# A change to a kernel

A Trainium2 kernel in Tile for eight cores. Each change is traced through the code before it is run; then its result is given, and at the end why.

## The inputs

From the reference program:

~~~python
kernel_name = 'mk_adaln_attn_ffn_d1_seqx_r8_5ad9c4'
~~~

The reference program's inputs, by name, type and shape, before any split over the cores:

~~~text
x: bfloat16 [128, 32, 256]
cond_2048: bfloat16 [128, 256]
L0_cond_rms_weight: bfloat16 [256]
L0_cond_Wk: bfloat16 [256, 256]
L0_cond_Wo: bfloat16 [256, 256]
L0_cond_ln_gamma: bfloat16 [256]
L0_cond_ln_beta: bfloat16 [256]
L0_attn_W_attn: bfloat16 [256, 768]
L0_attn_b_attn: bfloat16 [768]
L0_attn_W_proj: bfloat16 [256, 256]
L0_attn_b_proj: bfloat16 [256]
L0_cond2_W_ih: bfloat16 [256, 768]
L0_cond2_W_hh: bfloat16 [256, 768]
L0_cond2_b_ih: bfloat16 [768]
L0_cond2_b_hh: bfloat16 [768]
L0_ffn_weight: bfloat16 [256, 256]
L0_ffn_scale_weight: bfloat16 [256]
L0_ffn_bias: bfloat16 [256]
~~~

## The kernel

This version passes the check below.

~~~python
import numpy as np
import ml_dtypes
from concourse import bass, mybir
BF = mybir.dt.bfloat16
F32 = mybir.dt.float32
AF = mybir.ActivationFunctionType
OP = mybir.AluOpType
AX = mybir.AxisListType
ROUNDS = [(0, 16), (16, 16)]
CHUNKS = [(0, 8), (8, 8), (16, 8), (24, 4), (28, 1), (29, 2), (31, 1)]
def input_shard_spec():
    return {"x": (("core_a", "core_b", "hbm"), None, None)}
def _pack(d):
    off, arrs, o = {}, [], 0
    for k, a in d.items():
        a = np.asarray(a, dtype=np.float32)
        off[k] = (o, a.shape[1])
        arrs.append(a)
        o += a.shape[1]
    return off, np.concatenate(arrs, axis=1)
def _consts():
    p = np.arange(128)[:, None]
    c = np.arange(512)[None, :]
    c32, c128 = c[:, :32], c[:, :128]
    first = {"BS": (p // 4 == c32), "I128": (p == c128)}
    key, m = p % 32, 2.0 ** (-(8.0 / 32) * 1)
    val = np.where(key <= c32, (key - c32) * m, -30000.0).astype(np.float32)
    hi = val.astype(ml_dtypes.bfloat16).astype(np.float32)
    sel = np.zeros((128, 4))
    sel[0, 0] = sel[0, 2] = sel[1, 2] = sel[0, 3] = 1.0
    sel[1, 1] = sel[1, 3] = 0.5
    second = {
        "TM": (p // 8 == c // 32),
        "I32R": (p % 32 == c128 % 32),
        "I32X": (p % 32 == c // 16),
        "G4": (p // 32 == c128 // 32),
        "ONE32": (p // 32 == c32 // 8),
        "BB": np.where(p < 32, hi, np.where((p < 64) & (key <= c32), val - hi, 0.0)),
        "SEL": sel,
        "FQ": (p // 64 == c32 // 16) & (p % 16 == c32 % 16),
    }
    f = {
        "GM": (p // 8 == c128 // 8),
        "MS": (p % 8 == c[:, :8]),
        "MH": np.where((p // 8) % 4 == c[:, :4], 8.0 ** -0.5, 0.0),
        "MR": (p // 32 == c[:, :4]),
        "MJ": ((p // 16) % 4 == c[:, :4]),
        "EPS": np.full((128, 1), 1e-6),
    }
    (o1, a1), (o2, a2), (o3, a3) = _pack(first), _pack(second), _pack(f)
    return o1, a1.astype(ml_dtypes.bfloat16), o2, a2.astype(ml_dtypes.bfloat16), o3, a3
def kernel(tc, ins, outs):
    nc = tc.nc
    out = outs[0]
    x, cond = ins["x"], ins["cond_2048"]
    o1, a1, o2, a2, o3, a3 = _consts()
    c1_d = nc.inline_tensor(a1, name="c_first")
    c2_d = nc.inline_tensor(a2, name="c_second")
    cf_d = nc.inline_tensor(a3, name="c_f32")
    ET = mybir.EngineType
    with (
        tc.sbuf_pool(name="w", bufs=1) as W,
        tc.sbuf_pool(name="st", bufs=2) as ST,
        tc.psum_pool(name="ps", bufs=1) as PS,
        tc.manual_schedule(engines={ET.PE, ET.Activation, ET.DVE, ET.Pool}),
    ):
        def bank(i, shape=(128, 512), dt=F32):
            return PS.tile(list(shape), dt, tag="b%d" % i, name="b%d" % i)
        def mm(o, l, r, start, stop=True, tp=None):
            nc.tensor.matmul(o, l, r, start=start, stop=stop, skip_group_check=True, tile_position=tp)
        xt = W.tile([128, 4, 256], BF, name="xt")
        c1 = W.tile([128, a1.shape[1]], BF, name="c1")
        c2 = W.tile([128, a2.shape[1]], BF, name="c2")
        cf = W.tile([128, a3.shape[1]], F32, name="cf")
        wk = W.tile([128, 2, 256], BF, name="wk")
        wo = W.tile([128, 2, 256], BF, name="wo")
        watt = W.tile([128, 2, 768], BF, name="watt")
        wproj = W.tile([128, 2, 256], BF, name="wproj")
        wih = W.tile([128, 2, 768], BF, name="wih")
        whh = W.tile([128, 2, 768], BF, name="whh")
        wff = W.tile([128, 2, 256], BF, name="wff")
        wrow = W.tile([2, 128], BF, name="wrow")
        qrow = W.tile([2, 128], BF, name="qrow")
        vrow = W.tile([14, 128], BF, name="vrow")
        brow = W.tile([128, 768], BF, name="brow")
        frow = W.tile([128, 256], BF, name="frow")
        h0r = W.tile([16, 256], BF, name="h0r")
        def wview(n):
            return ins[n].rearrange("(k p) n -> p k n", p=128)
        def rows(n):
            return ins[n].rearrange("(n p) -> n p", p=128)
        def row(n):
            return ins[n].rearrange("(o n) -> o n", o=1)
        zt = W.tile([128, 512], BF, name="zt")
        nc.vector.memset(zt[:], 0.0)
        nc.sync.dma_start(out=xt[:], in_=x.rearrange("(g b) t e -> (b t) g e", g=4))
        nc.scalar.dma_start(out=c1[:], in_=c1_d[:, :])
        nc.sync.dma_start(out=wk[:], in_=wview("L0_cond_Wk"))
        nc.gpsimd.dma_start(out=wrow[:], in_=rows("L0_cond_rms_weight"))
        nc.gpsimd.dma_start(out=qrow[:], in_=cond[1:2, :].rearrange("o (n p) -> (o n) p", p=128))
        nc.sync.dma_start(out=cf[:], in_=cf_d[:, :])
        nc.scalar.preload_act_table_set("natural_log_exp_and_others")
        nc.sync.dma_start(out=wo[:], in_=wview("L0_cond_Wo"))
        nc.sync.dma_start(out=c2[:], in_=c2_d[:, :])
        nc.sync.dma_start(out=watt[:], in_=wview("L0_attn_W_attn"))
        for i, (n, k) in enumerate((("L0_cond_ln_gamma", 2), ("L0_cond_ln_beta", 2), ("L0_attn_b_attn", 6),
                                    ("L0_attn_b_proj", 2), ("L0_ffn_scale_weight", 2))):
            o = (0, 2, 4, 10, 12)[i]
            nc.gpsimd.dma_start(out=vrow[o:o + k, :], in_=rows(n))
        nc.vector.memset(brow[:, 0:384], 0.0)
        nc.vector.memset(brow[:, 384:768], 0.0)
        nc.vector.memset(frow[:], 0.0)
        RR = [W.tile([128, 32], F32, name="R%d" % i) for i in range(4)]
        for r in RR:
            nc.vector.memset(r[:], 0.0)
        nc.sync.dma_start(out=wproj[:], in_=wview("L0_attn_W_proj"))
        nc.sync.dma_start(out=wih[:], in_=wview("L0_cond2_W_ih"))
        nc.sync.dma_start(out=whh[:], in_=wview("L0_cond2_W_hh"))
        nc.gpsimd.dma_start(out=wff[:], in_=wview("L0_ffn_weight"))
        nc.sync.dma_start(out=brow[0:1, :], in_=row("L0_cond2_b_ih"))
        nc.sync.dma_start(out=brow[1:2, :], in_=row("L0_cond2_b_hh"))
        nc.sync.dma_start(out=frow[0:1, :], in_=row("L0_ffn_bias"))
        pid = nc.sync.partition_id()
        nc.sync.dma_start(out=h0r[:], in_=cond[bass.ds(pid * 16, 16), :])
        def C(k):
            src, (o, n) = (c1, o1[k]) if k in o1 else (c2, o2[k])
            return src[:, o:o + n]
        def Cf(k):
            o, n = o3[k]
            return cf[:, o:o + n]
        I128 = C("I128")
        wb = bank(3)
        def warm(n, cols=512):
            for _ in range(n):
                mm(wb[:, 0:cols], zt[:, 0:128], zt[:, 0:cols], start=True)
        whq = W.tile([128, 2, 768], BF, name="whq")
        whn = W.tile([128, 2, 768], BF, name="whn")
        wfs = W.tile([128, 2, 256], BF, name="wfs")
        for dst, gate, f in ((whq, 0, 0.25), (whq, 1, 0.5), (whq, 2, 0.125), (whn, 0, -0.5), (whn, 2, -0.25)):
            gs = slice(gate * 256, gate * 256 + 256)
            nc.gpsimd.tensor_scalar(dst[:, :, gs], whh[:, :, gs], f, 1.0, op0=OP.mult, op1=OP.mult)
        warm(99, 32)
        brp = [bank(kk) for kk in range(2)]
        for kk in range(2):
            for g in range(4):
                mm(brp[kk][:, g * 32: g * 32 + 32],
                   xt[:, g, kk * 128:(kk + 1) * 128], C("BS"), start=(g == 0))
        brT = W.tile([128, 2, 128], BF, name="brT")
        nc.vector.tensor_copy(brT[:, 0, :], brp[0][:, 0:128])
        nc.scalar.copy(brT[:, 1, :], brp[1][:, 0:128])
        wkT = W.tile([128, 2, 256], BF, name="wkT")
        woT = W.tile([128, 2, 256], BF, name="woT")
        def transpose_w(src, tags):
            tps = [bank(tag, (128, 1024), BF) for tag in tags]
            for hk in range(2):
                for ok in range(2):
                    nc.tensor.transpose(tps[hk][:, ok * 128: ok * 128 + 128],
                                        src[:, ok, hk * 128:(hk + 1) * 128], I128)
            return tps
        tpw = transpose_w(wk, (7, 6))
        nc.vector.tensor_copy(wkT[:, 0, :], tpw[0][:, 0:256])
        nc.scalar.copy(wkT[:, 1, :], tpw[1][:, 0:256])
        wqr = W.tile([2, 128], BF, name="wqr")
        nc.vector.tensor_mul(wqr[:], wrow[:], qrow[:])
        kp = bank(1)
        for kk in range(2):
            mm(kp[:, 0:256], brT[:, kk, :], wkT[:, kk, :], start=(kk == 0))
        sq = W.tile([128, 256], BF, name="sq")
        ssq = W.tile([128, 1], F32, name="ssq")
        nc.scalar.activation(sq[:], kp[:, 0:256], AF.Square, accum_out=ssq[:])
        wqp = bank(5, (128, 1024), BF)
        nc.tensor.transpose(wqp[:, 0:2], wqr[:], I128[:2, :2])
        wq = W.tile([128, 2], BF, name="wq")
        nc.vector.tensor_copy(wq[:], wqp[:, 0:2])
        vv = bank(5)
        for hk in range(2):
            for ok in range(2):
                mm(vv[:, hk:hk + 1], wk[:, ok, hk * 128:(hk + 1) * 128], wq[:, ok:ok + 1],
                   start=(hk == 0 and ok == 0))
        vvs = W.tile([128, 2], BF, name="vvs")
        nc.vector.tensor_copy(vvs[:], vv[:, 0:2])
        for kk in range(2):
            mm(vv[:, 8:9], brT[:, kk, :], vvs[:, kk:kk + 1], start=False)
        tpo = transpose_w(wo, (4, 0))
        num = W.tile([128, 1], F32, name="num")
        nc.vector.tensor_copy(num[:], vv[:, 8:9])
        lr = W.tile([128, 1], F32, name="lr")
        rr = W.tile([128, 1], F32, name="rr")
        nc.scalar.activation(lr[:], ssq[:], AF.Ln, scale=1.0 / 256, bias=Cf("EPS"))
        nc.scalar.activation(rr[:], lr[:], AF.Exp, scale=-0.5)
        sr = W.tile([128, 8], F32, name="sr")
        nc.vector.tensor_scalar(sr[:], Cf("MS"), rr[:], num[:], op0=OP.mult, op1=OP.mult)
        sc = W.tile([128, 1], F32, name="sc")
        nc.vector.tensor_mul(sc[:], rr[:], num[:])
        nc.scalar.copy(woT[:, 0, :], tpo[0][:, 0:256])
        nc.vector.tensor_copy(woT[:, 1, :], tpo[1][:, 0:256])
        sp = bank(1)
        mm(sp[:, 0:8], Cf("GM"), sr[:], start=True)
        bwp = bank(2)
        for kk in range(2):
            mm(bwp[:, 0:256], brT[:, kk, :], woT[:, kk, :], start=(kk == 0))
        nm = W.tile([128, 1], F32, name="nm")
        nc.vector.tensor_reduce(nm[:], sp[:, 0:8], axis=AX.X, op=OP.max, negate=True)
        ee = W.tile([128, 8], F32, name="ee")
        den = W.tile([128, 1], F32, name="den")
        es = W.tile([128, 1], F32, name="es")
        nc.scalar.activation(ee[:], sp[:, 0:8], AF.Exp, bias=nm[:], accum_out=den[:])
        nc.scalar.activation(es[:], sc[:], AF.Exp, bias=nm[:])
        brWo = W.tile([128, 256], BF, name="brWo")
        nc.vector.tensor_copy(brWo[:], bwp[:, 0:256])
        xp = [bank(4 + g) for g in range(4)]
        for g in range(4):
            mm(xp[g][:, 0:256], I128, xt[:, g, :], start=True)
        rden = W.tile([128, 1], F32, name="rden")
        nc.vector.reciprocal(rden[:], den[:])
        brWoS = W.tile([128, 256], BF, name="brWoS")
        nc.vector.tensor_scalar(brWoS[:], brWo[:], es[:], rden[:], op0=OP.mult, op1=OP.mult)
        TM = C("TM")
        mv = W.tile([128, 4, 2], F32, name="mv")
        bs = W.tile([128, 4, 6], F32, name="bs")
        lv = W.tile([128, 4], F32, name="lv")
        rs = W.tile([128, 4], F32, name="rs")
        nmr = W.tile([128, 4], F32, name="nmr")
        xh = W.tile([128, 4, 256], BF, name="xh")
        for g in range(4):
            mm(xp[g][:, 0:256], TM[:, g * 128:(g + 1) * 128], brWoS[:], start=False)
        vp = bank(2, (128, 1024), BF)
        nc.tensor.transpose(vp[:, 0:14], vrow[:], I128[:14, :14])
        warm(4)
        def rstd(p):
            s = slice(2 * p, 2 * p + 2)
            nc.scalar.activation(lv[:, s], mv[:, s, 1], AF.Ln, bias=Cf("EPS"))
            nc.scalar.activation(rs[:, s], lv[:, s], AF.Exp, scale=-0.5)
        def nmr_dve(g):
            s = slice(g, g + 1)
            nc.vector.scalar_tensor_tensor(nmr[:, s], mv[:, g, 0:1], -1.0, rs[:, s], op0=OP.mult, op1=OP.mult)
        def xh_act(g):
            s = slice(g, g + 1)
            nc.scalar.activation(xh[:, g, :], xp[g][:, 0:256], AF.Identity, bias=nmr[:, s], scale=rs[:, s])
        def xh_dve(g):
            s = slice(g, g + 1)
            nc.vector.tensor_scalar(xh[:, g, :], xp[g][:, 0:256], mv[:, g, 0:1], rs[:, s], op0=OP.subtract, op1=OP.mult)
        tpk = {}
        def xh_tr(g):
            h, o = g // 2, (g % 2) * 128
            for kk in range(2):
                if (h, kk) not in tpk:
                    tpk[h, kk] = bank(2 * h + kk, (128, 1024), BF)
                nc.tensor.transpose(tpk[h, kk][:, o:o + 128], xh[:, g, kk * 128:(kk + 1) * 128], I128)
        x1T = W.tile([128, 2, 512], BF, name="x1T")
        vc = W.tile([128, 14], F32, name="vc")
        gam, bet = vc[:, 0:2], vc[:, 2:4]
        def x1_half(h):
            cs = slice(h * 256, h * 256 + 256)
            nc.scalar.activation(x1T[:, 0, cs], tpk[h, 0][:, 0:256], AF.Identity, bias=bet[:, 0:1], scale=gam[:, 0:1])
            nc.vector.tensor_scalar(x1T[:, 1, cs], tpk[h, 1][:, 0:256], gam[:, 1:2], bet[:, 1:2], op0=OP.mult, op1=OP.add)
        def bst(g):
            nc.vector.bn_stats(bs[:, g, :], xp[g][:, 0:256])
        def bag(g):
            nc.vector.bn_aggr(mv[:, g, :], bs[:, g, :])
        bv = W.tile([128, 2], BF, name="bv")
        bp = W.tile([128, 2], F32, name="bp")
        bst(0)
        bst(1)
        bag(0)
        nc.vector.tensor_copy(vc[:], vp[:, 0:14])
        bag(1)
        rstd(0)
        bst(2)
        bst(3)
        nc.vector.tensor_copy(bv[:], vc[:, 8:10])
        nmr_dve(0)
        bag(2)
        bag(3)
        xh_act(0)
        xh_dve(1)
        misc = bank(2)
        for ok in range(2):
            for ik in range(2):
                mm(misc[:, ok:ok + 1], wproj[:, ik, ok * 128:ok * 128 + 128], bv[:, ik:ik + 1],
                   start=(ok == 0 and ik == 0))
        xh_tr(0)
        xh_tr(1)
        rstd(1)
        nc.vector.tensor_add(bp[:], misc[:, 0:2], vc[:, 10:12])
        nmr_dve(3)
        xh_dve(2)
        xh_act(3)
        x1_half(0)
        xh_tr(2)
        xh_tr(3)
        x1_half(1)
        qT = W.tile([128, 2, 512], BF, name="qT")
        kT = W.tile([128, 2, 512], BF, name="kT")
        kbd = W.tile([128, 2, 16, 4, 32], BF, name="kbd")
        pk = [bank(4 + hf) for hf in range(2)]
        pq = [bank(6 + hf) for hf in range(2)]
        def qk_mm(dst, off, hf, h):
            cs = slice(h * 256, h * 256 + 256)
            for kk in range(2):
                mm(dst[hf][:, cs], watt[:, kk, off + hf * 128: off + 128 + hf * 128], x1T[:, kk, cs],
                   start=(kk == 0 and h == 0))
        for h in range(2):
            qk_mm(pk, 256, 0, h)
            qk_mm(pq, 0, 0, h)
        for d, o in ((pk, 256), (pq, 0)):
            for h in range(2):
                qk_mm(d, o, 1, h)
        h0 = W.tile([128, 2, 16], BF, name="h0")
        h0q = W.tile([128, 2, 16], BF, name="h0q")
        nc.scalar.activation(kT[:, 0, :], pk[0][:], AF.Identity, bias=vc[:, 6:7])
        nc.vector.tensor_scalar(qT[:, 0, :], pq[0][:], vc[:, 4:5], None, op0=OP.add)
        nc.scalar.activation(kT[:, 1, :], pk[1][:], AF.Identity, bias=vc[:, 7:8])
        nc.scalar.activation(qT[:, 1, :], pq[1][:], AF.Identity, bias=vc[:, 5:6])
        def h0_mm(bk):
            hp = bank(bk, (128, 1024), BF)
            for kk in range(2):
                nc.tensor.transpose(hp[:, kk * 16:kk * 16 + 16], h0r[:, kk * 128:(kk + 1) * 128], I128[:16, :16])
            return hp
        def h0_e(hp):
            v = hp[:, 0:32].rearrange("p (k b) -> p k b", k=2)
            nc.scalar.activation(h0[:], v, AF.Copy, scale=2.0)
            nc.scalar.activation(h0q[:], v, AF.Copy, scale=4.0)
        def kexp(hf, h, eng):
            src = kT[:, hf, :].rearrange("p (b k) -> p b k", k=32)
            if eng == "p":
                nc.gpsimd.tensor_scalar(kbd[:, hf, :, h, :], src, Cf("MH")[:, h:h + 1], 1.0, op0=OP.mult, op1=OP.mult)
            else:
                nc.vector.tensor_scalar(kbd[:, hf, :, h, :], src, Cf("MH")[:, h:h + 1], None, op0=OP.mult)
        qx = [W.tile([128, 32, 4, nq], BF, name="qx%d" % r) for r, (q0, nq) in enumerate(ROUNDS)]
        def qexp(r, hfs=(0, 1), eng="v", js=range(4)):
            q0, nq = ROUNDS[r]
            lo, hi = hfs[0] * 16, hfs[-1] * 16 + 16
            for j in js:
                src = qT[:].rearrange("p f (b q) -> p (f b) q", q=32)[:, lo:hi, q0:q0 + nq]
                if eng == "s":
                    nc.scalar.activation(qx[r][:, lo:hi, j, :], src, AF.Copy, scale=Cf("MR")[:, j:j + 1])
                else:
                    nc.vector.tensor_scalar(qx[r][:, lo:hi, j, :], src, Cf("MR")[:, j:j + 1], None, op0=OP.mult)
        for h in range(4):
            kexp(0, h, "v" if h < 3 else "p")
        qexp(0, (0,))
        kexp(1, 2, "p")
        kexp(1, 3, "p")
        kexp(1, 0, "v")
        kexp(1, 1, "v")
        qexp(0, (1,), js=(0,))
        vcm = W.tile([128, 1024], BF, name="vcm")
        vbd = W.tile([128, 128, 4, 8], BF, name="vbd")
        def v_proj(g):
            pv = bank(2 + g)
            for bb in range(8):
                b = g * 8 + bb
                for kk in range(2):
                    for r in range(4):
                        wv = watt[:, kk, 512:768].rearrange("p (j h d) -> p j h d", h=4, d=8)[:, :, r, :]
                        mm(pv[32 * r:32 * r + 32, bb * 64:bb * 64 + 64],
                           x1T[:, kk, b * 32:b * 32 + 32], wv, start=(bb == 0 and kk == 0), tp=(0, 32 * r))
            return pv
        def v_evac(g, pv):
            nc.scalar.copy(vcm[:, g * 512:(g + 1) * 512], pv[:])
        def vmask(g, r, eng):
            src = vcm[:, g * 512:(g + 1) * 512].rearrange("p (u d) -> p u d", d=8)
            dst = vbd[:, g * 64:(g + 1) * 64, r, :]
            if eng == "s":
                nc.scalar.activation(dst, src, AF.Copy, scale=Cf("MR")[:, r:r + 1])
            elif eng == "v":
                nc.vector.tensor_scalar(dst, src, Cf("MR")[:, r:r + 1], None, op0=OP.mult)
            else:
                nc.gpsimd.tensor_scalar(dst, src, Cf("MR")[:, r:r + 1], 1.0, op0=OP.mult, op1=OP.mult)
        I32R, I32X = C("I32R"), C("I32X")
        P = [W.tile([128, 32, 4, nq], BF, name="P%d" % r) for r, (q0, nq) in enumerate(ROUNDS)]
        Pf = [p[:].rearrange("p f j q -> p (f j q)") for p in P]
        S, dgs, mxs = {}, {}, {}
        def s_bias(r, i, bk):
            q0, nq = ROUNDS[r]
            S[r, i] = bank(bk)
            mm(S[r, i][:].rearrange("p (f q) -> p f q", q=nq), I32R,
               C("BB")[:, q0:q0 + nq].unsqueeze(1).to_broadcast([128, 512 // nq, nq]), start=True)
        def s_mm(r, i):
            q0, nq = ROUNDS[r]
            n = 4 * nq
            for k in range(512 // n):
                f = i * (512 // n) + k
                mm(S[r, i][:, k * n:(k + 1) * n], kbd[:, f // 16, f % 16, :, :].rearrange("p h k -> p (h k)"),
                   qx[r][:, f, :, :].rearrange("p j q -> p (j q)"), start=False)
        def smax(r, i, part=None):
            if (r, i) not in mxs:
                mxs[r, i] = W.tile([128, 16], BF, name="mx%d%d" % (r, i))
            gs = slice(0, 16) if part is None else slice(part * 8, part * 8 + 8)
            nc.vector.tensor_reduce(mxs[r, i][:, gs], S[r, i][:].rearrange("p (b q) -> p b q", q=32)[:, gs, :],
                                    axis=AX.X, op=OP.max, apply_transpose=True, negate=True)
        def sdg(r, i, eng):
            dg = ST.tile([128, 32, 16], BF, name="dg", bufs=4)
            (nc.gpsimd if eng == "p" else nc.vector).tensor_tensor(
                dg[:], mxs[r, i][:].unsqueeze(1).to_broadcast([128, 32, 16]),
                I32X.rearrange("p (q b) -> p q b", b=16), op=OP.mult)
            dgs[r, i] = dg
        def g4(r, i):
            mm(S[r, i][:].rearrange("p (b q) -> p b q", q=32), C("G4"),
               dgs[r, i][:].rearrange("p q b -> p b q"), start=False)
        def pexp(r, i):
            nc.scalar.activation(Pf[r][:, i * 512:(i + 1) * 512], S[r, i][:], AF.Exp)
        wfT = W.tile([128, 2, 256], BF, name="wfT")
        wfq = W.tile([128, 2, 256], BF, name="wfq")
        wfn = W.tile([128, 2, 256], BF, name="wfn")
        attnT = [W.tile([128, 2, 16 * nq], BF, name="attnT%d" % r) for r, (q0, nq) in enumerate(ROUNDS)]
        xnT = W.tile([128, 2, 512], BF, name="xnT")
        AT, RI, SU_, PR = {}, {}, {}, {}
        def su_mm(r, hf, bk):
            q0, nq = ROUNDS[r]
            SU_[r, hf] = bank(bk)
            for j in range(4):
                mm(SU_[r, hf][32 * j:32 * j + 32, 0:16 * nq].rearrange("p (f q) -> p f q", q=nq), C("ONE32"),
                   P[r][:, hf * 16:hf * 16 + 16, j, :], start=True, tp=(0, 32 * j))
        def at_mm(r, hf, bk, bs_=range(16)):
            q0, nq = ROUNDS[r]
            shared = r == 1 and hf == 1
            if shared:
                AT[r, hf] = AT[r, 0][:, 256:512]
            elif bk is not None:
                AT[r, hf] = bank(bk)
            for b in bs_:
                for j in range(4):
                    u = b * 8 + hf * 4 + j
                    f = hf * 16 + b
                    mm(AT[r, hf][32 * j:32 * j + 32, b * nq:(b + 1) * nq],
                       vbd[:, u, :, :].rearrange("p h d -> p (h d)"),
                       P[r][:, f, j, :], start=(b == 0 and not shared), tp=(0, 32 * j))
        LS = {}
        def rinv_ln(r, hf):
            sl = SU_[r, hf][:, 0:16 * ROUNDS[r][1]]
            nc.scalar.activation(sl, sl, AF.Ln)
        def rinv_exp(r, hf):
            n = 16 * ROUNDS[r][1]
            RI[r, hf] = W.tile([128, n], F32, name="ri%d%d" % (r, hf))
            nc.scalar.activation(RI[r, hf][:], SU_[r, hf][:, 0:n], AF.Exp, scale=-1.0)
        RC, RP = {}, {}
        def sums(r, bk):
            nq = ROUNDS[r][1]
            RP[r] = bank(bk)
            for s in range(nq):
                mm(RP[r][:, s * 4:s * 4 + 4], Pf[r][:, s * 128:(s + 1) * 128],
                   C("G4").rearrange("p (h k) -> p h k", k=32)[:, :, 0], start=(s == 0))
        def recip(r, half):
            n = 4 * ROUNDS[r][1]
            if r not in RC:
                RC[r] = (W.tile([128, n], F32, name="rc%d" % r), W.tile([128, n // 4, 4, 4, 8], BF, name="rcx%d" % r))
            cs, ss = slice(half * n // 2, (half + 1) * n // 2), slice(half * n // 8, (half + 1) * n // 8)
            nc.vector.reciprocal(RC[r][0][:, cs], RP[r][:, cs])
            src = RC[r][0][:, cs].rearrange("p (s h) -> p s h", h=4).unsqueeze(3).to_broadcast([128, n // 8, 4, 8])
            for j in range(4):
                nc.gpsimd.tensor_scalar(RC[r][1][:, ss, j, :, :], src, Cf("MJ")[:, j:j + 1], 1.0, op0=OP.mult, op1=OP.mult)
        def spread(r, bk):
            nq = ROUNDS[r][1]
            RP[r, 0] = bank(bk)
            for s in range(nq):
                mm(RP[r, 0][:, s * 32:s * 32 + 32].rearrange("p (f q) -> p f q", q=nq),
                   RC[r][1][:, s].rearrange("p j h d -> p (j h d)"),
                   C("FQ").rearrange("p (f q) -> p f q", q=nq), start=(s == 0))
        def spread_e(r, hf):
            n = 16 * ROUNDS[r][1]
            RI[r, hf] = W.tile([128, n], F32, name="ri%d%d" % (r, hf))
            nc.scalar.copy(RI[r, hf][:], RP[r, 0][:, hf * n:(hf + 1) * n])
        def norm(r, hf):
            n = 16 * ROUNDS[r][1]
            nc.vector.tensor_tensor(attnT[r][:, hf, :], AT[r, hf][:, 0:n], RI[r, hf][:, 0:n], op=OP.mult)
        def proj_x(r, bks):
            q0, nq = ROUNDS[r]
            n = 16 * nq
            tiles = [bank(bk) for bk in bks]
            for ok in range(2):
                split = len(bks) == 2
                PR[r, ok] = tiles[ok][:, 0:n] if split else tiles[0][:, ok * n:(ok + 1) * n]
                for g in range(4):
                    mm(PR[r, ok][:, g * 4 * nq:(g + 1) * 4 * nq].rearrange("p (b t) -> p b t", t=nq),
                       xt[:, g, ok * 128:(ok + 1) * 128],
                       I128.rearrange("p (b t) -> p b t", t=32)[:, :, q0:q0 + nq],
                       start=(g == 0 and (ok == 0 or split)))
        def proj_w(r, ok, ik):
            mm(PR[r, ok], wproj[:, ik, ok * 128:(ok + 1) * 128], attnT[r][:, ik, :], start=False)
        def proj_e(r, ok, eng, lo=0, n=None):
            q0, nq = ROUNDS[r]
            n = nq if n is None else n
            dst = xnT[:, ok, (q0 + lo) * 16:(q0 + lo + n) * 16].rearrange("p (t b) -> p t b", b=16)
            src = PR[r, ok].rearrange("p (b t) -> p t b", t=nq)[:, lo:lo + n, :]
            if eng == "s":
                nc.scalar.activation(dst, src, AF.Identity, bias=bp[:, ok:ok + 1])
            else:
                nc.vector.tensor_scalar(dst, src, bp[:, ok:ok + 1], None, op0=OP.add)
        SEL = C("SEL")
        hs = W.tile([128, 2, 512], BF, name="hs")
        gbk = {}
        def ones(i, n):
            return SEL[:, i:i + 1].to_broadcast([128, n]).rearrange("p (s b) -> p s b", b=16)
        def r_bias(m, bk):
            gbk[0, m] = bank(bk)
            mm(gbk[0, m][:].rearrange("p (s b) -> p s b", b=16), brow[:, m * 128:m * 128 + 128], ones(2, 512), start=True)
        def r_x(s0, ns, kks=(0, 1), ms=(0, 1)):
            for m in ms:
                for kk in kks:
                    mm(gbk[0, m][:, s0 * 16:(s0 + ns) * 16], wih[:, kk, m * 128:m * 128 + 128],
                       xnT[:, kk, s0 * 16:(s0 + ns) * 16], start=False)
        def z_view(k, half):
            return gbk[1, k][:].rearrange("p (s m b) -> p s m b", m=2, b=16)[:, half * 8:half * 8 + 8]
        vb = W.tile([128, 6], F32, name="vb")
        def vb_mm(bk):
            tp = bank(bk)
            for m in range(2):
                mm(tp[:, m:m + 1], brow[:, 256 + m * 128:384 + m * 128], SEL[:, 2:3], start=(m == 0))
                mm(tp[:, 2 + 2 * m:4 + 2 * m], brow[:, 512 + m * 128:640 + m * 128], SEL[:, 1:4:2], start=False)
            return tp
        def copy(eng, dst, src):
            if eng == "s":
                nc.scalar.copy(dst, src)
            else:
                nc.vector.tensor_copy(dst, src)
        def z_seed(k, half, eng, bk=None):
            if bk is not None:
                gbk[1, k] = bank(bk)
            copy(eng, z_view(k, half), vb[:, 0:2].unsqueeze(1).unsqueeze(3).to_broadcast([128, 8, 2, 16]))
        def z_bias(k, half):
            for m in range(2):
                mm(z_view(k, half)[:, :, m, :], brow[:, 256 + m * 128:384 + m * 128], ones(2, 128), start=False)
        def pair_seed(k, bk, ns, eng):
            gbk[2, k] = bank(bk)
            copy(eng, pair_view(k)[:, 0:ns],
                 vb[:, 2:6].rearrange("p (m two) -> p m two", two=2).unsqueeze(1).unsqueeze(3).to_broadcast([128, ns, 2, 16, 2]))
        def pair_bias(k, s0):
            n = (8 - s0) * 16
            for m in range(2):
                for two in range(2):
                    mm(pair_view(k)[:, s0:, m, :, two], brow[:, 512 + m * 128:640 + m * 128], ones((1, 3)[two], n), start=False)
        def z_x(t0, kks=(0, 1), n=8):
            v = gbk[1, (t0 // 8) % 2][:].rearrange("p (s m b) -> p s m b", m=2, b=16)
            s0 = (t0 // 16) * 8 + t0 % 8
            for m in range(2):
                for kk in kks:
                    mm(v[:, s0:s0 + n, m, :], wih[:, kk, 256 + m * 128:256 + m * 128 + 128],
                       xnT[:, kk, t0 * 16:(t0 + n) * 16].rearrange("p (s b) -> p s b", b=16), start=False)
        def pair_view(k):
            return gbk[2, k][:].rearrange("p (s m b two) -> p s m b two", m=2, b=16, two=2)
        def pair_x(k, kks=(0, 1), s0=0, n=8):
            for m in range(2):
                for kk in kks:
                    mm(pair_view(k)[:, s0:s0 + n, m, :, 1], wih[:, kk, 512 + m * 128:512 + m * 128 + 128],
                       xnT[:, kk, k * 128 + s0 * 16:k * 128 + (s0 + n) * 16].rearrange("p (s b) -> p s b", b=16),
                       start=False)
        pv0 = v_proj(0)
        pv1 = v_proj(1)
        v_evac(0, pv0)
        qexp(0, (1,), "s", js=(1, 2, 3))
        v_evac(1, pv1)
        for i in range(2):
            s_bias(0, i, i)
        for i in range(2):
            s_mm(0, i)
        for i in range(2, 4):
            s_bias(0, i, i)
        for i in range(2, 4):
            s_mm(0, i)
        for g in range(2):
            for r in range(4):
                vmask(g, r, "p")
        for ok in range(2):
            nc.gpsimd.tensor_scalar(wfs[:, ok, :], wff[:, ok, :], vc[:, 12 + ok:13 + ok], 0.5, op0=OP.mult, op1=OP.mult)
        smax(0, 0)
        smax(0, 1)
        sdg(0, 0, "v")
        g4(0, 0)
        pexp(0, 0)
        smax(0, 2)
        sdg(0, 1, "v")
        sdg(0, 2, "v")
        hp = h0_mm(4)
        h0_e(hp)
        vbp = vb_mm(6)
        nc.scalar.copy(vb[:], vbp[:, 0:6])
        r_bias(0, 7)
        g4(0, 1)
        pexp(0, 1)
        g4(0, 2)
        pexp(0, 2)
        smax(0, 3)
        sdg(0, 3, "v")
        proj_x(0, (6,))
        s_bias(1, 1, 5)
        su_mm(0, 0, 0)
        rinv_ln(0, 0)
        g4(0, 3)
        pexp(0, 3)
        rinv_exp(0, 0)
        qexp(1, (0,))
        qexp(1, (1,))
        s_bias(1, 0, 4)
        s_mm(1, 0)
        su_mm(0, 1, 2)
        rinv_ln(0, 1)
        rinv_exp(0, 1)
        z_seed(0, 0, "s", 2)
        nc.scalar.preload_act_table(AF.Tanh)
        at_mm(0, 0, 1)
        at_mm(0, 1, 3)
        smax(1, 0)
        sdg(1, 0, "p")
        r_bias(1, 0)
        norm(0, 0)
        proj_w(0, 0, 0)
        proj_w(0, 1, 0)
        norm(0, 1)
        pair_seed(0, 3, 4, "v")
        proj_w(0, 0, 1)
        proj_w(0, 1, 1)
        s_mm(1, 1)
        pair_bias(0, 4)
        proj_e(0, 0, "v", 0, 4)
        proj_e(0, 1, "v", 0, 4)
        proj_e(0, 0, "s", 4, 12)
        smax(1, 1, 0)
        smax(1, 1, 1)
        sdg(1, 1, "p")
        every = [W.tile([128, tn, 256], BF, name="every%d" % i) for i, (t0, tn) in enumerate(CHUNKS)]
        fbk = {}
        with tc.collective(replica_groups=[list(range(8))], shared_outs=[e[:] for e in every],
                           sems=len(CHUNKS)) as cc:
            fill = {e: {t: [] for t in range(34)} for e in "pav"}
            def at(e, t, f, *a):
                fill[e][t].append(lambda: f(*a))
            def run(e, t):
                for f in fill[e][t]:
                    f()
            def sch(t, p=(), act=(), v=()):
                for e, fs in (("p", p), ("a", act), ("v", v)):
                    for f, *args in fs:
                        at(e, t, f, *args)
            def keep(bk, n):
                mm(bank(bk)[:, 0:n], zt[:, 0:128], zt[:, 0:n], start=True)
            sch(0, [(s_bias, 1, 2, 1), (s_mm, 1, 2)], [(proj_e, 0, 1, "s", 4, 12)], [(smax, 1, 2, 0)])
            sch(1, [(s_bias, 1, 3, 6), (s_mm, 1, 3), (r_x, 4, 4)], v=[(smax, 1, 2, 1), (sdg, 1, 2, "p")])
            sch(2, [(g4, 1, 0), (z_x, 4, (0, 1), 4), (pair_x, 0, (0, 1), 4, 4)], [(pexp, 1, 0)], [(smax, 1, 3, 0)])
            sch(3, [(g4, 1, 1), (at_mm, 1, 0, 4, range(7))], [(pexp, 1, 1)], [(smax, 1, 3, 1), (sdg, 1, 3, "p")])
            sch(4, [(at_mm, 1, 0, None, range(7, 9)), (g4, 1, 2), (keep, 5, 256)], [(pexp, 1, 2)])
            sch(5, [(at_mm, 1, 0, None, range(9, 12)), (g4, 1, 3), (keep, 5, 256)], [(pexp, 1, 3)], [(z_seed, 1, 0, "v", 1)])
            sch(6, [(sums, 1, 5), (z_x, 8)], [(pair_seed, 1, 6, 8, "s")], [(recip, 1, 0)])
            sch(7, [(pair_x, 1), (r_x, 8, 8)], v=[(recip, 1, 1)])
            sch(8, [(at_mm, 1, 0, None, range(12, 16)), (at_mm, 1, 1, None, range(8)), (z_bias, 0, 1)])
            sch(9, [(at_mm, 1, 1, None, range(8, 16)), (proj_x, 1, (3,))])
            sch(10, [(spread, 1, 5)], [(spread_e, 1, 0), (spread_e, 1, 1)], [(norm, 1, 0)])
            sch(11, [(proj_w, 1, 0, 0)], [(pair_seed, 2, 5, 8, "s")], [(norm, 1, 1)])
            sch(12, [(proj_w, 1, 1, 0), (proj_w, 1, 0, 1), (proj_w, 1, 1, 1)], [(proj_e, 1, 0, "s")])
            sch(13, [(pair_x, 2, (0,)), (z_x, 16, (0,))], [(proj_e, 1, 1, "s")])
            sch(14, [(pair_x, 2, (1,)), (z_x, 16, (1,))])
            sch(15, [(r_x, 16, 8)])
            sch(17, act=[(pair_seed, 3, 6, 8, "s")])
            sch(18, act=[(z_seed, 1, 1, "s")])
            sch(21, [(pair_x, 3)])
            sch(22, [(z_x, 24)])
            sch(23, [(r_x, 24, 8)])
            def wf_tr():
                fbk["w"] = transpose_w(wfs, (4, 3))
            def wf_e(k):
                nc.scalar.copy(wfT[:, k, :], fbk["w"][k][:, 0:256])
                nc.gpsimd.tensor_scalar(wfq[:, k, :], wfT[:, k, :], 0.5, 1.0, op0=OP.mult, op1=OP.mult)
                nc.gpsimd.tensor_scalar(wfn[:, k, :], wfT[:, k, :], -1.0, 1.0, op0=OP.mult, op1=OP.mult)
            at("p", 16, wf_tr)
            at("a", 16, wf_e, 0)
            at("a", 16, wf_e, 1)
            LAST = len(CHUNKS) - 1
            def halves(ci):
                rows_, fp = CHUNKS[ci][1] * 16, fbk[ci]
                if rows_ <= 32:
                    return [(fp[k % len(fp)][32 * k:32 * k + rows_, 0:128], slice(k * 128, k * 128 + 128), (0, 32 * k))
                            for k in range(2)]
                return [(fp[0][:rows_, 0:256], slice(0, 256), None)]
            def steps(ci):
                t0, tn = CHUNKS[ci]
                return slice(t0 * 16, (t0 + tn) * 16)
            def ffn_bias(ci, bks):
                nt = CHUNKS[ci][1] * 16
                fbk[ci] = [bank(bk) for bk in bks]
                for k, (fp, es, tp) in enumerate(halves(ci)):
                    mm(fp, SEL[:, 0:1].to_broadcast([128, nt]), frow[:, es], start=True, tp=tp)
            def ffn_x(ci):
                hv = halves(ci)
                for kk in range(2):
                    fp, _, tp = hv[kk % len(hv)]
                    mm(fp if tp else fp[:, kk * 128:kk * 128 + 128], xnT[:, kk, steps(ci)], I128, start=False, tp=tp)
            def ffn_mm(ci):
                for kk in range(2):
                    for fp, es, tp in halves(ci):
                        mm(fp, hs[:, kk, steps(ci)], wfT[:, kk, es], start=False, tp=tp)
            def ffn_out(ci):
                t0, tn = CHUNKS[ci]
                mine = W.tile([tn * 16, 256], BF, name="mine%d" % ci)
                for k, (fp, es, tp) in enumerate(halves(ci)):
                    copy("v" if ci == LAST and k == 0 else "s", mine[:, es], fp)
                inc = cc.remote_dma_broadcast_einops(every[ci][:], mine[:], remote_sem=cc.sems[ci],
                                                     repeat="R (t b) e -> S (R b) t e", sizes={"b": 16})
                cc.wait_inc(cc.sems[ci], inc, acquire=[every[ci][:]])
                nc.sync.dma_start(out=out[:, t0:t0 + tn, :], in_=every[ci][:])
            sch(17, [(ffn_bias, 0, (4,)), (ffn_x, 0)])
            sch(18, [(ffn_mm, 0)])
            sch(19, [(ffn_bias, 1, (3,)), (ffn_x, 1)], [(ffn_out, 0)])
            sch(20, [(ffn_mm, 1)], [(ffn_out, 1)])
            sch(24, [(ffn_bias, 2, (4,)), (ffn_x, 2)])
            sch(25, [(ffn_mm, 2)], [(ffn_out, 2)])
            sch(26, [(ffn_bias, 3, (3,)), (ffn_x, 3)])
            sch(27, [(ffn_bias, 4, (4,)), (ffn_x, 4)])
            sch(28, [(ffn_mm, 3)], [(ffn_out, 3)])
            sch(29, [(ffn_mm, 4), (ffn_bias, 5, (3,))], [(ffn_out, 4)])
            sch(30, [(ffn_x, 5), (ffn_bias, 6, (2, 5)), (ffn_x, 6)])
            sch(31, [(ffn_mm, 5)], [(ffn_out, 5)])
            hprev, qcur, nu = h0[:], h0q, None
            for t in range(32):
                rb, zb, pb = (gbk[0, 0], gbk[0, 1]), gbk[1, (t // 8) % 2], gbk[2, t // 8]
                zcol = zb[:].rearrange("p (s m b) -> p s m b", m=2, b=16)[:, (t // 16) * 8 + t % 8]
                rcol = [rb[m][:, t * 16:t * 16 + 16] for m in range(2)]
                pcol = pb[:].rearrange("p (s m b two) -> p s m b two", m=2, b=16, two=2)[:, t % 8]
                def rec(g, w, src, kk, m):
                    l = w[:, kk, g * 256 + m * 128:g * 256 + m * 128 + 128]
                    if g == 2:
                        mm(pcol[:, m], l, src[:, kk, :].unsqueeze(2).to_broadcast([128, 16, 2]), start=False)
                    else:
                        mm(rcol[m] if g == 0 else zcol[:, m, :], l, src[:, kk, :], start=False)
                def seq(w, src, items):
                    for g, kk, m in items:
                        rec(g, w, src, kk, m)
                for g, m in ((2, 0), (2, 1), (0, 0), (0, 1)):
                    seq(whq, qcur, [(g, kk, m) for kk in range(2)])
                if t == 0:
                    for kk in range(2):
                        r_x(0, 4, (kk,))
                        pair_x(0, (kk,), 0, 4)
                    z_x(0, (0, 1), 4)
                if nu is not None:
                    for kk in range(2):
                        seq(whn, nu, [(g, kk, m) for g in (0, 2) for m in range(2)])
                for kk in range(2):
                    for m in range(2):
                        rec(1, whq, hprev, kk, m)
                R = RR[2 * (t % 2):2 * (t % 2) + 2]
                for m in range(2):
                    nc.scalar.activation(R[m][:].rearrange("p (b two) -> p b two", two=2)[:, :, 1], rcol[m],
                                         AF.Tanh, scale=0.5)
                Z = ST.tile([128, 2, 16], F32, name="Z")
                nc.scalar.activation(Z[:], zcol, AF.Tanh, scale=0.5)
                so = [rb[m][:, (t - 2) * 16:t * 16] if t > 1 and t not in (7, 15, 23) else ST.tile([128, 32], F32, name="so%d" % m)[:]
                      for m in range(2)]
                N = []
                for m in range(2):
                    pin = pcol[:, m].rearrange("p b two -> p (b two)")
                    nc.vector.tensor_tensor_scan(so[m], R[m][:], pin, 0.0, op0=OP.mult, op1=OP.add)
                    n = ST.tile([128, 16], F32, name="N%d" % m)
                    nc.scalar.activation(n[:], so[m].rearrange("p (b two) -> p b two", two=2)[:, :, 1], AF.Tanh)
                    N.append(n)
                for e in ("ap", "pa")[min(t, 1)]:
                    run(e, t)
                q = ST.tile([128, 2, 16], BF, name="q")
                nuf = ST.tile([128, 2, 16], BF, name="nuf")
                nc.vector.scalar_tensor_tensor(q[:, :, :], Z[:], 1.0, hprev, op0=OP.add, op1=OP.mult)
                for m in range(2):
                    nc.vector.scalar_tensor_tensor(nuf[:, m, :], Z[:, m, :], -1.0, N[m][:], op0=OP.add, op1=OP.mult)
                hnew = hs[:, :, t * 16:(t + 1) * 16]
                if t == 31:
                    for w, src in ((wfq, q), (wfn, nuf)):
                        for kk in range(2):
                            for fp, es, tp in halves(LAST):
                                mm(fp, src[:, kk, :], w[:, kk, es], start=False, tp=tp)
                    break
                for m in range(2):
                    nc.vector.scalar_tensor_tensor(hnew[:, m, :], q[:, m, :], 0.5, nuf[:, m, :], op0=OP.mult, op1=OP.subtract)
                run("v", t)
                qcur, nu, hprev = q, nuf, hnew
            ffn_out(LAST)
~~~

## The check

Each version is built for the chip and then run in the instruction-level simulator with its race detector on. The run must end, and the outputs must be finite and agree with the reference within bounds. A version can fail by a data race, a semaphore race, a deadlock, NaN or inf, wrong values, a read of memory that it has not written, or a refusal by the build. The simulator fills memory that was never written with NaN and refuses most reads of bytes that still belong to an earlier tile. Tile gives a tile its slot at its first write; tiles of one tag take their slots in the order in which the code first writes them, while other ready work may be reordered; a deadlock over slots is found when the kernel is built. The race detector takes semaphore waits and drains, with what follows from them, as order. Queue order serves between TensorE's matmuls and transposes, except in the row-tile case below; on another engine it does not order a compute instruction's write after an earlier compute instruction's read, whatever the distance. It also counts as data races, when nothing orders them, two engines on one PSUM bank and 32-partition quadrant, reads included; two matmuls from different row tiles of one tiling mode into one bank and quadrant; and two Pool instructions in which different Q7 cores both read or both write the same 16 partitions, the cores being counted from each operand's start partition. A wait on an engine's compute instruction covers its earlier compute instructions. Most reads of SBUF or PSUM bytes last written under another tensor's name are refused, padding included.

## Change 1, to the kernel above

~~~diff
--- before.py
+++ after.py
@@ -633,15 +633,15 @@
                 for e, fs in (("p", p), ("a", act), ("v", v)):
                     for f, *args in fs:
                         at(e, t, f, *args)
-            def keep(bk, n):
-                mm(bank(bk)[:, 0:n], zt[:, 0:128], zt[:, 0:n], start=True)
+            def keep(bk, n, start=True):
+                mm(bank(bk)[:, 0:n], zt[:, 0:128], zt[:, 0:n], start=start)
             sch(0, [(s_bias, 1, 2, 1), (s_mm, 1, 2)], [(proj_e, 0, 1, "s", 4, 12)], [(smax, 1, 2, 0)])
             sch(1, [(s_bias, 1, 3, 6), (s_mm, 1, 3), (r_x, 4, 4)], v=[(smax, 1, 2, 1), (sdg, 1, 2, "p")])
             sch(2, [(g4, 1, 0), (z_x, 4, (0, 1), 4), (pair_x, 0, (0, 1), 4, 4)], [(pexp, 1, 0)], [(smax, 1, 3, 0)])
             sch(3, [(g4, 1, 1), (at_mm, 1, 0, 4, range(7))], [(pexp, 1, 1)], [(smax, 1, 3, 1), (sdg, 1, 3, "p")])
             sch(4, [(at_mm, 1, 0, None, range(7, 9)), (g4, 1, 2), (keep, 5, 256)], [(pexp, 1, 2)])
             sch(5, [(at_mm, 1, 0, None, range(9, 12)), (g4, 1, 3), (keep, 5, 256)], [(pexp, 1, 3)], [(z_seed, 1, 0, "v", 1)])
-            sch(6, [(sums, 1, 5), (z_x, 8)], [(pair_seed, 1, 6, 8, "s")], [(recip, 1, 0)])
+            sch(6, [(sums, 1, 5), (keep, 6, 256, False), (z_x, 8)], [(pair_seed, 1, 6, 8, "s")], [(recip, 1, 0)])
             sch(7, [(pair_x, 1), (r_x, 8, 8)], v=[(recip, 1, 1)])
             sch(8, [(at_mm, 1, 0, None, range(12, 16)), (at_mm, 1, 1, None, range(8)), (z_bias, 0, 1)])
             sch(9, [(at_mm, 1, 1, None, range(8, 16)), (proj_x, 1, (3,))])
~~~

### Trace

1. Hunk one gives `keep` a parameter `start=True` and passes it to `mm`; the old calls `(keep, 5, 256)` are unaltered. Hunk two inserts `(keep, 6, 256, False)` in the "p" list of step 6, between `sums` on bank 5 and `z_x` on bank 1. It touches pool tag `b6`, a [128, 512] F32 tile, columns 0 to 255, with `zt` as both operands. No semaphore is named.

2. Operands. `zt` is [128, 512] BF, written by `nc.vector.memset(zt[:], 0.0)`. The stationary slice is 128 columns, the moving slice 256, the output 256 fp32, or 1 KiB, inside one bank. These forms are legal for TensorE. Through `at`, the tuple becomes `keep(6, 256, False)`, so `start` is False.

3. Does `b6` change hands safely? At step 1, `(s_bias, 1, 3, 6)` makes S[1,3] the tile in bank 6 and `s_mm` fills it. `smax(1,3,0)` reads it at step 2 and `smax(1,3,1)` at step 3. At step 5 `g4(1,3)` accumulates and then `pexp(1,3)` reads all 512 columns. From t=1 the order is "pa", so step 6 first issues `sums`, then `keep`, then `z_x`, and afterwards `pair_seed(1, 6, 8, "s")`. `keep` gets its slot at its first write, after the release of S[1,3], which depends on `pexp(1,3)` and the `smax` reads. First writes in tag order are S[1,3], keep, gbk[2,1].

4. Can that wait close a cycle? `pexp(1,3)` needs `g4(1,3)` from PE step 5, ahead of `keep`; `sdg(1,3)` was queued at step 3. ScalarE's step 6 `pair_seed` waits for `keep`, while PE's `keep` waits for ScalarE's step 5. Each edge points backwards in program order, so neither a cycle nor a ScalarE/TensorE conflict on bank 6 appears.

5. Would the later gate values change? `pair_seed(1, 6, 8, "s")` writes 8*2*16*2 = 512 columns, all of the bank. Its followers `pair_x(1)` at step 7 and `rec` for t=8 to 15 use `start=False` and need set bits. `s_bias(1,3,6)` used `start=True` over 512 columns and 128 partitions, so all bits are set. The Trainium skill's PSUM page says that a matmul without `first_mm` does not clear bits and that ScalarE writes do not touch them. `keep` therefore leaves every bit set, and the seed replaces the data. The eventual values would be unchanged.

6. What does `keep` itself do with bank 6? Per the same skill page, where the bit is set such a matmul adds to the existing element, and where it is clear it overwrites. Columns 0 to 255 have set bits, so the result is old value plus zero. The old value is the S[1,3] score, finite, last written by `g4(1,3)` under S[1,3]'s tensor. The fresh tile from `bank(6)` has had no write of its own. Thus the accumulate needs 128*256 words that still belong to the earlier tile.

7. Do earlier uses make the same kind of read? `pair_seed(0, 3, 4, "v")` seeds columns 0 to 255 of bank 3, and `pair_bias(0, 4)` goes to columns 256 to 511. There `at_mm(0,1)` had `start=True` in each quadrant at b=0 and covered only 256 columns, so those bits are clear and the matmul overwrites. `z_bias(0,1)` on bank 2 is alike, after `su_mm(0,1,2)` with 256 columns. In `qk_mm`, h=1 goes to bits cleared by h=0. `at_mm(1,1)` uses the upper half of its own AT[1,0] tile, with bits cleared by that tile's start. The older `keep(5, 256)` calls have `start=True`. None accumulates on a foreign tile's set words; the new call does.

8. Remaining places. `sums` has `start=(s == 0)` on its own bank 5 tile; `z_x(8)` adds to gbk[1,1], seeded at step 5 by `z_seed(1, 0, "v", 1)`. Both are unaffected.

9. Weighing: order, slots and final numbers hold. The fault is the accumulating write on a fresh tile whose set bits make it consume S[1,3]'s bytes. It is the same on every schedule and comes before `pair_seed` hides the result. The open point is whether the simulator counts the accumulate as a read; since it follows the written-bits and refuses reads of another tensor's bytes, a refusal at step 6 is the likelier forecast.

Verdict before the run: it reads memory that it has not written, or goes out of bounds (chance of passing: 30 in 100).

### Result

The version read memory that it had not written, or went out of bounds.

~~~text
concourse.bass_interp.WorkerFailure: Worker process crashed during simulation: 1 (exit code 1), 2 (exit code 1), 3 (exit code 1), 4 (exit code 1), 5 (exit code 1), 6 (exit code 1), 7 (exit code 1), 8 (exit code 1)
Worker 1 raised RuntimeError: Attempt to read data for psum tensor b6_1301 (id: 53) accessed memory that's potentially conflicting with
- b6_1006 (line 68, id: 47)
(The other workers' errors are in this exception's `raise
~~~

## Trying a fix

Step 6 found it: `b6_1301` (id 53) is the fresh tile of `keep(6, 256, False)`, and `b6_1006` (id 47) is S[1,3]; the set bits make the matmul add to the older tile's words. The message is cut after "raise". `pair_seed` still needs all 512 columns' bits set.

~~~diff
--- before.py
+++ after.py
@@ -642,5 +642,5 @@
             sch(4, [(at_mm, 1, 0, None, range(7, 9)), (g4, 1, 2), (keep, 5, 256)], [(pexp, 1, 2)])
             sch(5, [(at_mm, 1, 0, None, range(9, 12)), (g4, 1, 3), (keep, 5, 256)], [(pexp, 1, 3)], [(z_seed, 1, 0, "v", 1)])
-            sch(6, [(sums, 1, 5), (keep, 6, 256, False), (z_x, 8)], [(pair_seed, 1, 6, 8, "s")], [(recip, 1, 0)])
+            sch(6, [(sums, 1, 5), (keep, 6, 512, True), (z_x, 8)], [(pair_seed, 1, 6, 8, "s")], [(recip, 1, 0)])
             sch(7, [(pair_x, 1), (r_x, 8, 8)], v=[(recip, 1, 1)])
             sch(8, [(at_mm, 1, 0, None, range(12, 16)), (at_mm, 1, 1, None, range(8)), (z_bias, 0, 1)])
~~~

With `start=True` the matmul overwrites and consumes no older word. Width 512 sets every bit again; 256 would leave columns 256 to 511 clear, and `pair_x` and `rec` would then overwrite the seed there. The output fills exactly one 2 KiB bank, and `zt` has 512 written columns. Tile order and slots stay as in the run that reached simulation. The remaining risk is a second fault that the refusal hid. Chance of passing: 93 in 100.

The patched version passed the check.

The run confirms that `(keep, 6, 512, True)` passes the check; it was not run on a chip. The patch cures the fault: the matmul overwrites instead of adding to S[1,3]'s words. It gives up the added call's `start=False` form and its 256-column width. That a width of 256 would have lost seed columns was argued from the code, not tested. No other printed place needs mending.

## Why change 1 failed

Two rules decide. By the Trainium skill's PSUM page a matmul without `first_mm` accumulates where the written-bit is set. The check, for its part, refuses such a read of bytes last written under another tensor's name. Before the change no matmul with `start=False` touched tag `b6` between `g4(1,3)` and `pair_seed(1, 6, 8, "s")`, whose write under the new tile's own name covers all 512 columns.

On a chip only the checker objects: `pexp(1,3)` has already read the scores, zero is added to them, the bits stay set, and `pair_seed(1, 6, 8, "s")` then overwrites all 512 columns. Not run on a chip.

The trace in hindsight. The forecast was right, and step 6 decided it. The result settles the doubt left open in step 9, whether the simulator counts an accumulating matmul as a read of the old bytes: it does, and refuses it. Step 7's comparison with `pair_bias(0, 4)` and `z_bias(0,1)`, whose columns had clear bits, agrees with the passing kernel and with the patched version.

To carry over. When a matmul with `start=False` is the first write to some columns of a new PSUM tile, check whether written-bits left by the slot's earlier tile are still set there, for then the matmul reads that tile's bytes even if it only adds zero.
